# A change to a kernel

A Trainium2 kernel in Tile for eight cores. Each change is traced through the code before it is run; then its result is given, and at the end why.

## The inputs

From the reference program:

~~~python
kernel_name = 'mk_macaron_d1_jaxref_r4_8cde1e'
~~~

The reference program's inputs, by name, type and shape, before any split over the cores:

~~~text
L0_attn_x: bfloat16 [2, 2048, 256]
L0_attn_in_proj_w: bfloat16 [1024, 256]
L0_attn_conv_w: bfloat16 [512, 4]
L0_attn_conv_b: bfloat16 [512]
L0_attn_x_proj_w: bfloat16 [96, 512]
L0_attn_dt_proj_w: bfloat16 [512, 64]
L0_attn_dt_proj_b: bfloat16 [512]
L0_attn_A_log: bfloat16 [512, 16]
L0_attn_D: bfloat16 [512]
L0_attn_out_proj_w: bfloat16 [256, 512]
L0_attn_c_fc_w: bfloat16 [512, 256]
L0_attn_c_proj_w: bfloat16 [256, 512]
L0_ffn_gate_w: bfloat16 [8, 256]
L0_ffn_gate_b: bfloat16 [8]
L0_ffn_W1: bfloat16 [8, 256, 1024]
L0_ffn_b1: bfloat16 [8, 1024]
L0_ffn_W2: bfloat16 [8, 1024, 256]
L0_ffn_b2: bfloat16 [8, 256]
~~~

## The kernel

This version passes the check below. Parts that the changes do not touch are left out, as marked.

~~~python
from contextlib import ExitStack, contextmanager
import concourse.bass as bass
import concourse.tile as tile
from concourse import mybir
from concourse.kernels.custom_comms.mesh import (
    tile_mesh_allgather_device,
    tile_mesh_alltoall_device,
    tile_mesh_reducescatter_device,
)
from concourse.replica_groups import PhysicalAddress, get_dma_mask_from_physical, logical_to_physical_core_id
BF = mybir.dt.bfloat16
F32 = mybir.dt.float32
U32 = mybir.dt.uint32
I32 = mybir.dt.int32
I16 = mybir.dt.int16
ALU = mybir.AluOpType
AF = mybir.ActivationFunctionType
AX = mybir.AxisListType
G8 = [list(range(8))]
FRONT = [(0, 1), (0, 0), (1, 1), (1, 0)]
CAP = 640
NH = 10
LN_EPS = 1e-5
RMS_EPS = 1.1920928955078125e-07
def input_shard_spec():
    q = ("core_b", "hbm")
    a = ("core_a", "core_b", "hbm")
    return {
        "L0_attn_x": ("core_a", None, None),
        "L0_ffn_W1": (a, None, None),
        "L0_ffn_b1": (a, None),
        "L0_ffn_W2": (a, None, None),
        "L0_ffn_b2": (a, None),
        "L0_attn_dt_proj_w": (q, None),
        "L0_attn_dt_proj_b": (q,),
        "L0_attn_A_log": (q, None),
        "L0_attn_D": (q,),
    }
class K:
    def __init__(self, tc, ins, outs, es):
        self.tc, self.nc, self.ins, self.out = tc, tc.nc, ins, outs[0]
        self.cst = es.enter_context(tc.sbuf_pool(name="cst", bufs=1))
# ... lines 43 to 53 stand in the diff
            return self.pa.tile(shape, dt, name=f"psa{self.nt}", tag="a")
        return pool.tile(shape, dt, name=f"psb{self.nt}", tag="b")
    def setup(self):
        nc, ins, c = self.nc, self.ins, self.cst
        self.pid = nc.partition_id()
        self.b4 = (self.pid // 4) * 4
        self.q = self.pid % 4
        self.xin = c.tile([128, 4, 256], BF, name="xin")
        first = []
        for h in range(2):
            first.append(nc.sync.dma_start(out=self.xin[:, 2 * h:2 * h + 2, :],
                                           in_=ins["L0_attn_x"][0, bass.ds(self.q * 256 + h * 1024, 256), :]
                                           .rearrange("(k p) d -> p k d", p=128)))
        gw = c.tile([8, 256], BF, name="gw")
        nc.scalar.dma_start(out=gw[:], in_=ins["L0_ffn_gate_w"][:, :])
        self.gb = c.tile([128, 8], BF, name="gb")
        nc.scalar.dma_start(out=self.gb[:], in_=ins["L0_ffn_gate_b"][:].unsqueeze(0).to_broadcast([128, 8]))
        b1b = c.tile([8, 128], BF, name="b1b")
        nc.scalar.dma_start(out=b1b[:], in_=ins["L0_ffn_b1"][0].rearrange("(k p) -> k p", p=128))
        self.b2 = c.tile([128, 256], BF, name="b2")
        nc.scalar.dma_start(out=self.b2[:], in_=ins["L0_ffn_b2"][:, :].to_broadcast([128, 256]))
        self.W1 = c.tile([128, 2, 1024], BF, name="W1")
        d = nc.sync.dma_start(out=self.W1[:], in_=ins["L0_ffn_W1"][0].rearrange("(k p) f -> p k f", p=128))
        self.in_order(d, *first)
        self.first = first + [d]
        self.W2 = c.tile([128, 8, 256], BF, name="W2")
        d = nc.sync.dma_start(out=self.W2[:], in_=ins["L0_ffn_W2"][0].rearrange("(k p) d -> p k d", p=128))
        self.in_order(d, *first)
        self.ones = c.tile([128, 128], BF, name="ones")
        nc.vector.memset(self.ones[:], 1.0)
        self.zero = c.tile([128, 1024], BF, name="zero")
        nc.vector.memset(self.zero[:], 0.0)
        self.idf = c.tile([128, 128], F32, name="idf")
        nc.gpsimd.memset(self.idf[:], 1.0)
        nc.gpsimd.affine_select(out=self.idf[:], in_=self.idf[:], pattern=[[-1, 128]], compare_op=ALU.is_equal,
                                fill=0.0, base=0, channel_multiplier=1)
        io = c.tile([128, 128], I32, name="io_i")
        nc.gpsimd.iota(io[:], pattern=[[1, 128]], base=0, channel_multiplier=0)
        iop = c.tile([128, 1], I32, name="iop_i")
        nc.gpsimd.iota(iop[:], pattern=[[0, 1]], base=0, channel_multiplier=1)
        self.h128 = c.tile([128, NH], I16, name="h128")
        nc.gpsimd.iota(self.h128[:], pattern=[[128, NH]], base=0, channel_multiplier=0)
        self.U = c.tile([128, 128], BF, name="U")
        nc.gpsimd.affine_select(out=self.U[:], in_=self.zero[:, 0:128], pattern=[[1, 128]], compare_op=ALU.is_ge,
                                fill=-1.0, base=0, channel_multiplier=-1)
        self.idb = c.tile([128, 128], BF, name="idb")
        nc.vector.tensor_copy(self.idb[:], self.idf[:])
        self.iof = c.tile([128, 128], F32, name="iof")
        nc.vector.tensor_copy(self.iof[:], io[:])
        self.iop = c.tile([128, 1], F32, name="iop")
        nc.vector.tensor_copy(self.iop[:], iop[:])
        m32 = c.tile([128, 32], F32, name="m32f")
        nc.vector.reduce_sum(m32[:], self.idf[:].rearrange("p (j t) -> p t j", j=4), axis=AX.X)
        self.m32 = c.tile([128, 32], BF, name="m32")
        nc.vector.tensor_copy(self.m32[:], m32[:])
        self.blk = c.tile([128, 32], F32, name="blk")
        nc.vector.tensor_copy(self.blk[:].rearrange("p (b h g) -> p b h g", b=2, h=2),
                              self.iof[:, 1:33].rearrange("p (h b g) -> p b h g", b=2, h=2))
        self.ecol = c.tile([128, 1], F32, name="ecol")
        nc.vector.tensor_copy(self.ecol[:], self.iof[:, bass.ds(self.pid, 1)])
        p = self.ps([128, 3, 8], BF)
        for k in range(2):
            nc.tensor.transpose(p[:, k, :], gw[:, k * 128:(k + 1) * 128], self.idb[0:8, 0:8])
        nc.tensor.transpose(p[:, 2, :], b1b[:], self.idb[0:8, 0:8])
        self.gwT = {F32: c.tile([128, 3, 8], F32, name="gwT"), BF: c.tile([128, 3, 8], BF, name="gwTb")}
        nc.scalar.copy(self.gwT[BF][:], p[:])
        nc.scalar.copy(self.gwT[F32][:], p[:])
        self.b1 = self.gwT[F32][:, 2, :]
        p = self.ps([128, 8])
        for k in range(2):
            nc.tensor.matmul(p[:], self.ones[:], self.gwT[BF][:, k, :], start=(k == 0), stop=(k == 1))
        self.ngs = c.tile([128, 8], F32, name="ngs")
        nc.scalar.activation(self.ngs[:], p[:], AF.Copy, scale=-1.0)
        self.part = [self.dr.tile([4096, 256], BF, name=f"part{i}") for i in range(2)]
        self.xd = [self.dr.tile([4096, 256], BF, name=f"xd{i}") for i in range(2)]
        self.ri = [self.keep.tile([128, 2, 8, 4], F32, name=f"ri{i}", tag="ri") for i in range(2)]
        self.rp = [self.keep.tile([128, 2, 8, 4], F32, name=f"rp{i}", tag="rp") for i in range(2)]
        self.zeroed = {}
    def tr(self, dst, srcs, ev):
        nc = self.nc
        n, w = len(srcs), srcs[0].shape[0]
        rows = srcs[0].shape[1]
        p = self.ps([rows, n, w], BF)
        for i, s in enumerate(srcs):
            nc.tensor.transpose(p[:, i, :], s, self.idb[0:w, 0:w])
        if ev == "v":
            nc.vector.tensor_copy(dst, p[:])
        else:
            nc.scalar.copy(dst, p[:])
    def warm(self, n):
        p = self.ps([128, 512], pool=self.pb)
        for i in range(n):
            self.nc.tensor.matmul(p[:], self.idb[:], self.zero[:, 0:512], start=(i == 0), stop=(i == n - 1))
    def load_mamba(self):
        nc, ins = self.nc, self.ins
# ... lines 149 to 154 left out
        with nc.allow_non_contiguous_dma("small vectors"):
# ... lines 156 to 158 left out
            ld.dma_start(out=own[:, 16:17], in_=ins["L0_attn_dt_proj_b"][:].unsqueeze(1))
            ld.dma_start(out=own[:, 17:18], in_=ins["L0_attn_D"][:].unsqueeze(1))
# ... lines 161 to 167 left out
        nc, ins = self.nc, self.ins
# ... lines 169 to 175 left out
    def setup_mamba(self):
# ... lines 177 to 189 left out
        p = self.ps([128, 4, 96], BF)
        for m in range(4):
            nc.tensor.transpose(p[:, m, :], xpw[:, m * 128:(m + 1) * 128], self.idb[0:96, 0:96])
        for lo, hi, to in ((0, 64, 0), (80, 96, 64), (64, 80, 80)):
            nc.scalar.copy(self.xpT[:, :, to:to + hi - lo], p[:, :, lo:hi])
# ... lines 195 to 211 left out
    def scale_own(self, last):
# ... lines 213 to 219 left out
        nc.gpsimd.tensor_scalar(self.dt_b30[:], self.dt_b, -1.0, 30.0, ALU.mult, ALU.add)
        self.A = c.tile([128, 16], F32, name="A")
        nc.scalar.activation(self.A[:], so[:, 0:16], AF.Exp)
        nc.gpsimd.tensor_scalar(self.A[:], self.A[:], -1.0, None, ALU.mult)
        self.idD = c.tile([128, 128], BF, name="idD")
        nc.gpsimd.tensor_scalar(self.idD[:], self.idb[:], so[:, 17:18], None, ALU.mult)
    def scale_taps(self, m, last=None):
        nc, win = self.nc, self.w_win
        w = self.stg.tile([128, 4, 256], BF, name=f"wk4_{m}")
        for k in range(4):
            if m == 0:
                self.in_order(nc.gpsimd.tensor_scalar(w[:, k, :], win[:, m, :], self.sm[:, m, k:k + 1], None, ALU.mult),
# ... lines 232 to 274 left out
    def scope(self, name, **pools):
        old = {k: getattr(self, k, None) for k in pools}
        with ExitStack() as es:
            for k, n in pools.items():
                setattr(self, k, es.enter_context(self.tc.sbuf_pool(name=f"{name}_{k}", bufs=n, reuse_waits="tile")))
            yield
        for k, v in old.items():
            setattr(self, k, v)
    def route_logits(self, li, h, x):
# ... lines 284 to 286 left out
        for t in range(2):
            p = self.ps([128, 2, 128], dt)
            for k in range(2):
                nc.tensor.transpose(p[:, k, :], x[:, 2 * h + t, k * 128:(k + 1) * 128],
                                    self.idb[:] if li == 0 else self.idf[:])
            nc.scalar.copy(xT[:, t], p[:])
        return xT
    def route_mm(self, li, xT):
        nc = self.nc
        dt = BF if li == 0 else F32
        lp = self.ps([128, 2, 8])
# ... lines 298 to 302 left out
    def route_stats(self, li, h, x):
# ... lines 304 to 308 left out
        for t in range(2):
            nc.vector.tensor_scalar(gs[:, t, :], self.ngs[:], mv[:, t, 0:1], None, ALU.mult)
        self.rsqrt(rs[:], rs[:])
        return mv, rs, gs
    def route_shift(self, mv, rs, gs):
        for t in range(2):
            self.nc.vector.scalar_tensor_tensor(gs[:, t, :], gs[:, t, :], rs[:, t, :], self.gb[:], ALU.mult, ALU.add)
    def route_norm(self, li, h, x, mv, rs, eng):
        xnb = self.keep.tile([128, 2, 256], BF, name=f"xnb{li}{h}", tag=f"xnb{h}")
        def step(k):
            eng.tensor_scalar(xnb[:, k, :], x[:, 2 * h + k, :], mv[:, k, 0:1], rs[:, k, :],
                              ALU.subtract, ALU.mult)
        return xnb, [lambda k=k: step(k) for k in range(2)]
    def route_pick(self, li, h, lp, rs, gs, fill=()):
# ... lines 323 to 325 left out
        for t in range(2):
            nc.vector.scalar_tensor_tensor(lg[:, t, :], lp[:, t, :], rs[:, t, :], gs[:, t, :], ALU.mult, ALU.add)
# ... lines 328 to 336 left out
        nc.vector.tensor_tensor(ex[:], srt[:], srt[:, :, 0:1].to_broadcast([128, 2, 8]), ALU.subtract)
        nc.scalar.activation(ex[:], ex[:], AF.Exp)
        ri = self.keep.tile([128, 2, 2], F32, name=f"si{li}{h}", tag=f"si{h}")
# ... lines 340 to 346 left out
        nc.vector.tensor_tensor(rp[:], ex[:, :, 0:2], z[:].to_broadcast([128, 2, 2]), ALU.mult)
        return ri, rp
    def route_send(self, li, items):
        tc, xd = self.tc, self.xd[li]
        sends = [(self.ri[li][:, h], r[0][:].rearrange("p k c -> p (k c)"), "R p c -> S p R c") for h, r, _ in items]
        sends += [(self.rp[li][:, h], r[1][:].rearrange("p k c -> p (k c)"), "R p c -> S p R c") for h, r, _ in items]
        sends += [(xd[h * 2048:(h + 1) * 2048, :], xnb[:], "R p k d -> S (R k p) d") for h, _, xnb in items]
# ... lines 354 to 360 left out
    def expert_rows(self, li):
        nc, tc, wk, rot = self.nc, self.tc, self.ewk, self.erot
# ... lines 363 to 376 left out
        ct = self.ps([128, 2, 64])
# ... lines 378 to 381 left out
        for c in range(2):
            blocks = ct[:, 0, c * 32:(c + 1) * 32]
            nc.vector.tensor_tensor_scan(inc[:, c, :], self.ones[:, 0:32], blocks, float(c * CAP), ALU.mult, ALU.add)
# ... lines 385 to 388 left out
        for c in range(2):
            nc.vector.scalar_tensor_tensor(keep[:, c, :], pos[:, c, :], float((c + 1) * CAP), M[:, c, :],
                                           ALU.is_le, ALU.mult)
        pr = small("pr")
        for c in range(2):
            nc.gpsimd.tensor_tensor(by_token(pr[:, c, :]), rpv[:, :, :, :, c], by_token(keep[:, c, :]), ALU.mult)
        prob = small("prob", two=False)
        nc.gpsimd.tensor_tensor(prob[:], pr[:, 0, :], pr[:, 1, :], ALU.add)
        sl = small("sl")
        nc.vector.tensor_tensor(sl[:], pos[:], keep[:], ALU.mult)
        slot = small("slot", I16, two=False)
        nc.vector.scalar_tensor_tensor(slot[:], sl[:, 0, :], -1.0, sl[:, 1, :], ALU.add, ALU.add)
# ... lines 401 to 405 left out
        ohi = nc.vector.tensor_tensor(oh[:], hi[:].unsqueeze(2).to_broadcast([128, 32, NH]),
                                      self.h128[:].unsqueeze(1).to_broadcast([128, 32, NH]), ALU.is_equal)
        R = wk.tile([128, 32, 3, NH], BF, name=f"R{li}", tag="R")
        for j in range(2):
            sj = slice(16 * j, 16 * j + 16)
            nc.scalar.activation(R[:, sj, 0, :], oh[:, sj], AF.Copy, scale=self.iop[:])
            nc.gpsimd.tensor_tensor(R[:, sj, 1, :], oh[:, sj], self.blk[:, sj].unsqueeze(2).to_broadcast([128, 16, NH]),
                                    ALU.mult)
            nc.gpsimd.tensor_tensor(R[:, sj, 2, :], oh[:, sj], prob[:, sj].unsqueeze(2).to_broadcast([128, 16, NH]),
                                    ALU.mult)
# ... lines 416 to 418 left out
        inv = self.ps([128, 3, NH])
        for j in range(4):
            ohl = wk.tile([128, 128, 8], BF, name=f"ohl{li}{j}", tag=f"ohl{j}")
            nc.vector.tensor_tensor(ohl[:], lo[:, j * 8:(j + 1) * 8].unsqueeze(1).to_broadcast([128, 128, 8]),
# ... lines 423 to 432 left out
        nc.vector.scalar_tensor_tensor(tokf[:], sv[:, 1, :], 128.0, sv[:, 0, :], ALU.mult, ALU.add)
# ... lines 434 to 436 left out
        nc.vector.tensor_scalar(emp[:], tokf[:], 128.0, 16384.0, ALU.is_lt, ALU.mult)
        si = wk.tile([128, NH], U32, name=f"si{li}", tag="si")
        nc.vector.scalar_tensor_tensor(si[:], tokf[:], -128.0, emp[:], ALU.add, ALU.max)
        xg = wk.tile([128, NH, 256], BF, name=f"xg{li}", tag="xg")
        ga = [nc.gpsimd.indirect_dma_start(out=xg[:, h, :], out_offset=None, in_=xd[:, :],
                                           in_offset=bass.IndirectOffsetOnAxis(ap=gi[:, h:h + 1], axis=0))
# ... lines 443 to 450 left out
        def turn(ch):
            XT = rot.tile([128, 2, 256], BF, name=f"XT{li}_{ch}", tag="XT")
            p = self.ps([128, 2, 2, 128], BF)
# ... lines 454 to 458 left out
        def hidden(ch, XT):
            hm = rot.tile([128, 8, 256], BF, name=f"hm{li}_{ch}", tag="hm")
            for f in range(8):
                p = self.ps([128, 256], pool=self.pb)
# ... lines 463 to 470 left out
        def rows(ch, hm):
            for s in range(2):
# ... lines 473 to 475 left out
                p = self.ps([128, 256])
# ... lines 477 to 480 left out
                nc.vector.scalar_tensor_tensor(yb[:], p[:], sv[:, 2, h:h + 1], pb2[:], ALU.mult, ALU.add)
                sc = nc.gpsimd.indirect_dma_start(out=part[:, :],
                                                  out_offset=bass.IndirectOffsetOnAxis(ap=si[:, h:h + 1], axis=0),
# ... lines 484 to 487 left out
                self.scat.append(sc)
# ... lines 489 to 496 left out
    def combine(self, li, order, warm):
# ... lines 498 to 500 left out
        with tc.collective(replica_groups=G8, shared_outs=[r[:] for r in rcv], sems=4) as cc:
            inc = []
            for i, (h, k) in enumerate(order):
                inc.append(cc.remote_dma_broadcast_einops(rcv[i][:], pv[h, k], remote_sem=cc.sems[i],
# ... lines 505 to 509 left out
        def total(i, x, out):
            h, k = order[i]
            p = self.ps([128, 256], pool=self.pb)
            for r in range(8):
                nc.tensor.matmul(p[:], self.idb[:], rcv[i][:, r], start=(r == 0), stop=(r == 7))
            nc.vector.scalar_tensor_tensor(out[:, 2 * h + k, :], p[:], 0.5, x[:, 2 * h + k, :], ALU.mult, ALU.add)
        return total
    def mamba_tiles(self):
        nc, wk = self.nc, self.wk
# ... lines 519 to 522 left out
        self.BT = wk.tile([128, 2, 8, 16], BF, name="BT")
        self.D = [[], []]
        self.dtuT = wk.tile([128, 2, 8, 128], BF, name="dtuT")
# ... lines 526 to 529 left out
        self.Ba = [wk.tile([128, 8, 32], F32, name=f"Ba{h}") for h in range(2)]
# ... lines 531 to 534 left out
    def norm(self, h, t, x1, between=()):
        nc, wk = self.nc, self.wk
# ... lines 537 to 539 left out
        w = wk.tile([128, 2], F32, name=f"nw{b}")
# ... lines 541 to 545 left out
        nc.vector.tensor_scalar(w[:, 1:2], mv[:, 1:2], 1.0 + RMS_EPS, RMS_EPS * LN_EPS, ALU.mult, ALU.add)
        self.rsqrt(w[:], w[:])
        self.nw[b] = mv, w
    def scaled(self, h, t, x1):
        nc, b = self.nc, 2 * h + t
        mv, w = self.nw[b]
        xm = self.xm[b] = self.wk.tile([128, 256], BF, name=f"xm{b}")
        nc.vector.tensor_scalar(xm[:], x1[:, b, :], mv[:, 0:1], w[:, 1:2], ALU.subtract, ALU.mult)
    def normed(self, h, x1, x2):
        for b in (2 * h, 2 * h + 1):
            mv, w = self.nw[b]
            self.nc.gpsimd.tensor_scalar(x2[:, b, :], x1[:, b, :], mv[:, 0:1], w[:, 0:1], ALU.subtract, ALU.mult)
    def turn(self, h, t):
        nc, tc, wk, xm, xh = self.nc, self.tc, self.wk, self.xm[2 * h + t], self.xh
        p = self.ps([128, 2, 128], BF)
        for k in range(2):
            nc.tensor.transpose(p[:, k, :], xm[:, k * 128:(k + 1) * 128], self.idb[:])
        if t:
            hs = wk.tile([128, 6], BF, name=f"hs{h}")
            nc.scalar.copy(hs[:].rearrange("p (k c) -> p k c", k=2), p[:, :, 125:128])
        nc.vector.tensor_copy(xh[:, :, h, 3 + t * 128:131 + t * 128], p[:])
        if t:
            ha = self.ha[h] = wk.tile([128, 8, 6], BF, name=f"ha{h}")
            tile_mesh_allgather_device(tc, ha[:], hs[:], "R p c -> S p R c", replica_groups=G8)
    def halo(self, h):
        nc = self.nc
        nc.vector.tensor_copy(self.hal[:, :, 4 * h + 1:4 * h + 5, :],
                              self.ha[h][:].rearrange("p (b q) c -> p b q c", b=2))
        hv = self.hal[:].rearrange("p b n c -> p (b n) c")
        nc.vector.tensor_copy(self.xh[:, :, h, 0:3].unsqueeze(1),
                              hv[:, bass.ds((self.pid // 4) * 9 + (self.q + 4 * h), 1), :]
                              .rearrange("p o (k c) -> p o k c", k=2))
    def gates_mm(self, h, m2):
        nc, xh = self.nc, self.xh
        p = self.ps([128, 2, 256], pool=self.pb)
# ... lines 581 to 583 left out
                                 start=(k == 0), stop=(k == 1))
        self.zp[h, m2] = p
    def gates_act(self, h, m2):
        self.nc.scalar.activation(self.zs[h][:, 2 * m2:2 * m2 + 2, :], self.zp[h, m2][:], AF.Silu)
    def project(self, h, m):
        nc, xh, us = self.nc, self.xh, self.us[h]
        p = self.ps([128, 256])
        for j in range(4):
            for k in range(2):
                nc.tensor.matmul(p[:], self.WkT[:, m, j, k, :], xh[:, k, h, j:j + 256],
                                 start=(j == 0 and k == 0), stop=(j == 3 and k == 1))
        nc.scalar.activation(us[:, m, :], p[:], AF.Silu, bias=self.sm[:, m, 4:5])
        nc.vector.tensor_copy(us[:, 4 + m, :], us[:, m, :])
    def send(self, h):
        nc, tc, wk = self.nc, self.tc, self.wk
        us = self.us[h]
        p = self.ps([80, 256])
        for m in range(4):
            nc.tensor.matmul(p[:], self.xpT[:, m, 0:80], us[:, m, :], start=(m == 0), stop=(m == 3))
        xl = wk.tile([80, 256], BF, name=f"xl{h}")
        nc.vector.tensor_copy(xl[:], p[:])
        p = self.ps([128, 2, 16])
        for t in range(2):
            for m in range(4):
                nc.tensor.matmul(p[:, t, :], us[:, m, t * 128:(t + 1) * 128], self.xpT[:, m, 80:96],
                                 start=(m == 0), stop=(m == 3))
        bt = wk.tile([128, 32], F32, name=f"bt{h}")
        nc.vector.tensor_copy(bt[:], p[:].rearrange("p t s -> p (t s)"))
        ur, dl, Ba, cd = self.ur[h], self.dl[h], self.Ba[h], self.cd[h]
        with tc.collective(replica_groups=G8, shared_outs=[ur[:], dl[0:64], Ba[:], cd[:, :, :]], sems=4) as cc:
            n = [cc.remote_dma_broadcast_einops(dl[0:64], xl[0:64, :], remote_sem=cc.sems[0], repeat="R p t -> S p R t"),
                 cc.remote_dma_broadcast_einops(Ba[:], bt[:], remote_sem=cc.sems[1], repeat="R p t -> S p R t"),
                 cc.remote_dma_broadcast_einops(ur[:], us[:], remote_sem=cc.sems[2], rearrange="R p S t -> S p R t"),
                 cc.remote_dma_broadcast_einops(cd[:, :, :], xl[64:80, :], remote_sem=cc.sems[3],
                                                repeat="R p t -> S R p t")]
            for i, o in enumerate((dl[0:64], Ba[:], ur[:], cd[:, :, :])):
                cc.wait_inc(cc.sems[i], n[i], acquire=[o])
    def steps_a(self, h):
        nc = self.nc
        b1k = self.b4 * 256
# ... lines 624 to 630 stand in the diff
                nc.scalar.activation(m[:], p[:], AF.Relu, scale=-1.0, bias=self.dt_b30[:])
                nc.scalar.activation(m[:], m[:], AF.Exp, scale=-1.0, bias=self.c30[:])
            else:
                nc.vector.tensor_scalar(m[:], p[:], self.dt_b, 30.0, ALU.add, ALU.min)
                nc.scalar.activation(m[:], m[:], AF.Exp)
            nc.scalar.activation(m[:], m[:], AF.Ln, bias=1.0)
            self.sp.append((p, m))
    def steps_b(self, h):
        nc = self.nc
        b1k = self.b4 * 256
        urf = self.ur[h][:].rearrange("p r t -> p (r t)")
        self.dtu = dtu = []
        for t2 in range(2):
            sl = slice(h * 1024 + t2 * 512, h * 1024 + (t2 + 1) * 512)
            p, m = self.sp[t2]
            nc.vector.scalar_tensor_tensor(self.dt[:, sl], p[:], self.dt_b, m[:], ALU.add, ALU.max)
            dtu.append(self.rot2.tile([128, 512], BF, name=f"dtu{h}{t2}", tag="dtu"))
            (nc.gpsimd if h else nc.vector).tensor_tensor(dtu[t2][:], self.dt[:, sl],
                                                          urf[:, bass.ds(b1k + t2 * 512, 512)], ALU.mult)
# ... lines 650 to 667 stand in the diff
            nc.gpsimd.tensor_copy(self.BT[:, h].rearrange("p (r k) s -> p r (k s)", r=4),
                                  self.Ba[h][:, bass.ds(self.b4, 4), :])
        D = self.wk.tile([128, 8, 4, 32], BF, name=f"D{h}{sg}")
        self.last_D = nc.gpsimd.tensor_tensor(D[:], self.m32[:].unsqueeze(1).unsqueeze(1).to_broadcast([128, 8, 4, 32]),
                                self.BT[:, h, :, 4 * sg:4 * sg + 4].unsqueeze(3).to_broadcast([128, 8, 4, 32]),
                                ALU.mult)
        self.D[h].append(D)
    def decay(self, n, halves=None):
        h, s = n // 16, n % 16
        if n not in self.dA:
            self.dA[n] = self.rot.tile([128, 1024], F32, name=f"dA{n}", tag="dA")
# ... lines 679 to 700 stand in the diff
        for s in range(4):
            nc.sync.dma_start(out=Cb[:, s].rearrange("p (r t) -> p r t", r=4),
                              in_=self.cd[h][bass.ds(self.b4, 4), 4 * sg + s, :].unsqueeze(0)
                              .to_broadcast([128, 4, 256]))
    def collect(self, n, halves=(0, 1)):
        nc, h, s = self.nc, n // 16, n % 16
        if s == 0:
            self.yp[h] = [self.ps([128, 512], pool=self.pb) for _ in range(2)]
        if s == 1:
            urf = self.ur[h][:].rearrange("p r t -> p (r t)")
            for t2 in range(2):
                nc.tensor.matmul(self.yp[h][t2][:], self.idD[:], urf[:, bass.ds(self.b4 * 256 + t2 * 512, 512)],
                                 start=False, stop=False)
        for t2 in halves:
            nc.tensor.matmul(self.yp[h][t2][:], self.idb[:], self.g[n][:, t2 * 512:(t2 + 1) * 512],
                             start=(s == 0), stop=(s == 15))
            if s == 15:
                nc.scalar.copy(self.ys[:, bass.ds(self.b4 + 2 * t2, 2), :].rearrange("p r t -> p (r t)"),
                               self.yp[h][t2][:])
        if s == 15 and 1 in halves:
            yr = self.yr[h] = self.keep.tile([128, 8, 256], BF, name=f"yr{h}", tag="rcv0")
            tile_mesh_alltoall_device(self.tc, yr[:], self.ys[:], replica_groups=G8)
    def scan(self, hooks):
        nc = self.nc
        for n in range(32):
# ... lines 726 to 738 stand in the diff
            for sl in parts:
                dve = n in (2, 5, 8, 15, 30, 31)
                m = (nc.vector if dve else nc.gpsimd).tensor_tensor(g[:, sl], H[:, sl], self.Cb[gr][:, si, sl],
                                                                    ALU.mult)
                if not dve:
                    self.in_order(m, self.last_D)
            if n == 5:
# ... lines 746 to 754 stand in the diff
                hooks[n]()
        self.collect(29)
        self.collect(30)
        self.collect(31, (0,))
        self.collect(31, (1,))
    def back_gate(self, h):
        nc = self.nc
        yz = self.yz = self.wk.tile([128, 4, 256], BF, name=f"yz{h}", tag="yz")
        for t in range(2):
            sl = slice(t * 128, t * 128 + 128)
            nc.vector.tensor_tensor(yz[:, :, sl], self.yr[h][:, bass.ds(self.b4, 4), sl], self.zs[h][:, :, sl],
                                    ALU.mult)
    def pair(self, h, w, dt=F32):
        if h:
            return [self.ps([128, w], dt) for _ in range(2)]
        p = self.ps([128, 2, w], dt)
        return [p[:, 0], p[:, 1]]
    def back_split(self, h, x2):
        nc, wk = self.nc, self.wk
        x2 = x2[:, 2 * h:2 * h + 2]
        self.xhi[h] = wk.tile([128, 2, 256], BF, name=f"xhi{h}")
        self.xlo[h] = wk.tile([128, 2, 256], BF, name=f"xlo{h}")
        nc.scalar.copy(self.xhi[h][:], x2)
        nc.gpsimd.tensor_tensor(self.xlo[h][:], x2, self.xhi[h][:], ALU.subtract)
    def back_out(self, h):
        nc = self.nc
        p = self.po = self.pair(h, 256)
        for t in range(2):
            for x in (self.xhi[h], self.xlo[h]):
                nc.tensor.matmul(p[t][:], self.idb[:], x[:, t, :], start=(x is self.xhi[h]), stop=False)
            for m in range(4):
                nc.tensor.matmul(p[t][:], self.yz[:, m, t * 128:(t + 1) * 128], self.woT[:, m, :],
                                 start=False, stop=(m == 3))
    def back_turn(self, h):
        nc, wk = self.nc, self.wk
        xb = self.xb = wk.tile([128, 2, 256], BF, name=f"xb{h}", tag="xb")
        hT = self.hT = wk.tile([128, 2, 256], BF, name=f"hT{h}", tag="hT")
        for t in range(2):
            (nc.vector.tensor_copy if h and t else nc.scalar.copy)(xb[:, t], self.po[t][:])
        pT = self.pair(h, 256, BF)
        for t in range(2):
            for k in range(2):
                nc.tensor.transpose(pT[t][:, k * 128:(k + 1) * 128], xb[:, t, k * 128:(k + 1) * 128], self.idb[:])
            o, src = hT[:, :, t * 128:(t + 1) * 128], pT[t][:].rearrange("p (k c) -> p k c", k=2)
            (nc.vector.tensor_copy if h and t else nc.scalar.copy)(o, src)
# ... lines 800 to 807 left out
    def back_scale(self, h):
        nc = self.nc
        ms = self.ms = self.st.tile([128, 2, 1], F32, name=f"rms{h}", tag="rms")
        nc.vector.tensor_scalar(ms[:].rearrange("p t o -> p (t o)"), self.ss[:], 1.0 / 256, RMS_EPS, ALU.mult, ALU.add)
        nc.vector.reciprocal(ms[:], ms[:])
    def back_up(self, h, e2):
# ... lines 814 to 816 left out
        p = self.ps([128, 2, 256])
# ... lines 818 to 821 left out
        r = self.rot2.tile([128, 2, 256], BF, name=f"mr{h}{e2}", tag="mr")
        nc.scalar.activation(r[:], p[:], AF.Relu)
        o = self.hd[:, 2 * e2:2 * e2 + 2, :]
        if h:
            nc.vector.tensor_tensor(o, r[:], r[:], ALU.mult)
        else:
            nc.scalar.activation(o, r[:], AF.Square)
    def back_down(self, h):
        nc = self.nc
        p = self.po = self.pair(h, 256)
        for es in (((0, 1), (2, 3)) if h else (range(4),)):
            for t in range(2):
                for e in es:
                    nc.tensor.matmul(p[t][:], self.hd[:, e, t * 128:(t + 1) * 128], self.cpT[:, e, :],
                                     start=(e == 0), stop=(e == 3))
    def back_add(self, h, x1):
        for t in range(2):
            x = x1[:, 2 * h + t]
            self.nc.vector.scalar_tensor_tensor(x, self.po[t][:], self.ms[:, t, :], x, ALU.mult, ALU.add)
    def run(self, es):
        nc, tc = self.nc, self.tc
        nc.scalar.preload_act_table_set("natural_log_exp_and_others")
        x1 = self.keep.tile([128, 4, 256], F32, name="x1")
        x2 = self.keep.tile([128, 4, 256], F32, name="x2")
        xo = self.keep.tile([128, 4, 256], BF, name="xo")
        E = mybir.EngineType
        with tc.manual_schedule(engines={E.PE, E.Activation, E.DVE}):
            self.setup()
            with self.scope("ld", stg=1, wk=1):
                self.load_mamba()
                x = self.xin
                xT = [self.route_logits(0, h, x) for h in range(2)]
                lp = [self.route_mm(0, xT[h]) for h in range(2)]
                sv = [self.route_stats(0, h, x) for h in range(2)]
                for h in range(2):
                    self.route_shift(*sv[h])
                nm = [self.route_norm(0, h, x, *sv[h][:2], nc.vector) for h in range(2)]
                rt = [self.route_pick(0, 0, lp[0], *sv[0][1:]), self.route_pick(0, 1, lp[1], *sv[1][1:], nm[0][1])]
                self.warm(8)
                for f in nm[1][1]:
                    f()
                self.route_send(0, [(h, rt[h], nm[h][0]) for h in range(2)])
                self.scale_small()
                self.scale_taps(1)
                with self.scope("moe0", ewk=1, erot=3):
                    self.expert_rows(0)
                    total = self.combine(0, FRONT, 12)
            with self.scope("mb", wk=1, rot=3, rot2=2, rot4=5):
                self.mamba(total, x1, x2)
            fin = es.enter_context(self.scope("fin", wk=1, ewk=1, erot=3))
            self.xa = self.wk.tile([128, 8, 4, 256], BF, name="xa")
            nc.gpsimd.memset(self.xa[:], 0.0)
            self.expert_rows(1)
# ... lines 875 to 881 stand in the diff
            total(i, self.xin, x1)
            fill = [lambda: self.scaled(*FRONT[i - 1], x1), lambda: self.turn(*FRONT[i - 2])]
# ... lines 884 to 892 stand in the diff
                self.turn(*FRONT[3])
            if m == 1:
                for m2 in range(2):
                    self.gates_act(0, m2)
            if m == 2:
                self.halo(1)
        for m2 in range(2):
            self.gates_mm(1, m2)
        self.send(0)
        for m2 in range(2):
            self.gates_act(1, m2)
        for m in range(4):
            self.project(1, m)
        nc.scalar.preload_act_table_set("natural_log_exp_and_others")
        self.steps_a(0)
        self.send(1)
        self.warm(7)
        self.load_C(0)
        for sg in range(4):
            self.diag(0, sg)
# ... lines 913 to 918 stand in the diff
        r = {}
        def stats():
            r["s"] = self.route_stats(1, 0, x1)
            r["n"], fs = self.route_norm(1, 0, x1, *r["s"][:2], nc.gpsimd)
            for f in fs:
                f()
        def shift():
            self.route_shift(*r["s"])
        def turn():
            r["t"] = self.route_logits(1, 0, x1)
        def logits():
            r["l"] = self.route_mm(1, r["t"])
        def both(*fs):
            def f():
                for g in fs:
                    g()
            return f
        self.scan({
            2: lambda: self.diag(1, 2),
            6: lambda: self.steps_a(1),
            5: lambda: self.diag(1, 3),
            8: lambda: self.steps_b(1),
            10: lambda: self.steps_c(1),
            13: lambda: self.back_split(0, x2),
            14: lambda: self.back_split(1, x2),
            20: lambda: self.back_gate(0),
            21: lambda: self.back_out(0),
            22: lambda: self.back_turn(0),
            23: both(lambda: self.back_stats(0, x1), lambda: self.back_scale(0)),
            24: lambda: self.back_up(0, 0),
            26: lambda: self.back_up(0, 1),
            27: lambda: self.back_down(0),
            28: lambda: self.back_add(0, x1),
            29: both(turn, stats),
            30: both(logits, shift),
# ... lines 954 to 959 stand in the diff
        self.back_stats(1, x1)
        self.back_up(1, 0)
        self.back_up(1, 1)
        self.back_scale(1)
        self.back_down(1)
        self.back_add(1, x1)
        xT = self.route_logits(1, 1, x1)
        lp = self.route_mm(1, xT)
        self.warm(6)
        sv = self.route_stats(1, 1, x1)
        xnb, fs = self.route_norm(1, 1, x1, *sv[:2], nc.gpsimd)
        for f in fs:
            f()
        self.route_shift(*sv)
        self.route_send(1, [(1, self.route_pick(1, 1, lp, *sv[1:]), xnb)])
    def combine_out(self, x1, xo):
        nc, tc, xa = self.nc, self.tc, self.xa
        order = [(0, 0), (0, 1), (1, 0), (1, 1)]
        rcv = [self.keep.tile([128, 8, 256], BF, name=f"rcv1_{i}", tag=f"rcv{i}") for i in range(4)]
        pv = self.part[1][:, :].rearrange("(h s k p) d -> h k s p d", h=2, s=8, k=2)
        with tc.collective(replica_groups=G8, shared_outs=[r[:] for r in rcv] + [xa[:]], sems=9) as cc:
            inc = []
            for i, (h, k) in enumerate(order):
                inc.append(cc.remote_dma_broadcast_einops(rcv[i][:], pv[h, k], remote_sem=cc.sems[i], local_sem=cc.sems[8],
                                                          rearrange="R S p d -> S p R d"))
                self.after(cc.last_trigger, *self.scat)
            for i in range(4):
                cc.wait_inc(cc.sems[i], inc[i], acquire=[rcv[i][:]])
            cc.wait_inc(cc.sems[8], 64, acquire_for_writing=[self.part[1][:, :]])
            self.warm(10)
            for i in range(4):
                p = self.ps([128, 256], pool=self.pb)
                for r in range(8):
                    nc.tensor.matmul(p[:], self.idb[:], rcv[i][:, r], start=(r == 0), stop=(r == 7))
                nc.vector.scalar_tensor_tensor(xo[:, i, :], p[:], 0.5, x1[:, i, :], ALU.mult, ALU.add)
            for arm in tc.SwitchCoreId([mybir.EngineType.Pool], n=256):
                rank, base = arm.logical % 8, arm.logical - arm.logical % 8
                root = logical_to_physical_core_id(base, arm.node_id_4)
                at = PhysicalAddress.from_phys(root, node_id=arm.node_id_4)
# ... lines 999 to 1011 left out
def kernel(tc, ins, outs):
    with ExitStack() as es:
        K(tc, ins, outs, es).run(es)
~~~

## The check

Each version is built for the chip and then run in the instruction-level simulator with its race detector on. The run must end, and the outputs must be finite and agree with the reference within bounds. A version can fail by a data race, a semaphore race, a deadlock, NaN or inf, wrong values, a read of memory that it has not written, or a refusal by the build. The simulator fills memory that was never written with NaN and refuses most reads of bytes that still belong to an earlier tile. Tile gives a tile its slot at its first write; tiles of one tag take their slots in the order in which the code first writes them, while other ready work may be reordered; a deadlock over slots is found when the kernel is built.

## Change 1, to the kernel above

~~~diff
--- before.py
+++ after.py
@@ -43,11 +43,18 @@
         self.keep = es.enter_context(tc.sbuf_pool(name="keep", bufs=1))
         self.st = es.enter_context(tc.sbuf_pool(name="st", bufs=3))
         self.dr = es.enter_context(tc.tile_pool(name="dr", bufs=1, space=bass.MemoryType.DRAM))
-        self.pa = es.enter_context(tc.psum_pool(name="pa", bufs=4))
-        self.pb = es.enter_context(tc.psum_pool(name="pb", bufs=4))
+        self.banks = es.enter_context(ExitStack())
+        self.npsum = 0
+        self.psum(pa=4, pb=4)
         self.nt = 0
         self.last_exp = None
         self.silus = []
+    def psum(self, **pools):
+        self.banks.close()
+        self.npsum += 1
+        for k, n in pools.items():
+            setattr(self, k, self.banks.enter_context(
+                self.tc.psum_pool(name=f"{k}{self.npsum}", bufs=n, reuse_waits="tile")))
     def ps(self, shape, dt=F32, pool=None):
         self.nt += 1
         if pool is None:
@@ -624,7 +631,7 @@
         dlf = self.dl[h][0:64].rearrange("p r t -> p (r t)")
         self.sp = []
         for t2 in range(2):
-            p = self.ps([128, 512], pool=self.pb if h else None)
+            p = self.ps([128, 512])
             nc.tensor.matmul(p[:], self.dtT[:, 0, :], dlf[:, bass.ds(b1k + t2 * 512, 512)], start=True, stop=True)
             m = self.rot2.tile([128, 512], F32, name=f"spm{h}{t2}", tag="spm")
             if h:
@@ -650,18 +657,13 @@
     def steps_c(self, h):
         nc, dtu = self.nc, self.dtu
         for t2 in range(2):
-            if h == 0 and t2 == 0:
-                self.decay(0, (0,))
             p = self.ps([128, 4, 128], BF)
             for c in range(4):
                 nc.tensor.transpose(p[:, c, :], dtu[t2][:, c * 128:(c + 1) * 128], self.idb[:])
-            (nc.scalar.copy if h or t2 == 0 else nc.vector.tensor_copy)(self.dtuT[:, h, t2 * 4:(t2 + 1) * 4, :], p[:])
-            if h == 0 and t2 == 0:
-                self.decay(0, (1,))
-                self.inputs(0, 0)
-            if h == 0 and t2 == 1:
-                for i in range(1, 8):
-                    self.inputs(0, i, split=True)
+            nc.scalar.copy(self.dtuT[:, h, t2 * 4:(t2 + 1) * 4, :], p[:])
+            if h == 0:
+                self.decay(0, (t2,))
+                self.inputs(0, (t2,))
     def diag(self, h, sg):
         nc = self.nc
         if sg == 0:
@@ -679,22 +681,16 @@
         for lo, hi in [(t2 * 512, t2 * 512 + 512) for t2 in halves] if halves else [(0, 1024)]:
             self.nc.scalar.activation(self.dA[n][:, lo:hi], self.dt[:, h * 1024 + lo:h * 1024 + hi], AF.Exp,
                                       scale=self.A[:, s:s + 1])
-    def inputs(self, gr, i, split=False):
-        nc = self.nc
-        h, sg, cq, j = gr // 4, gr % 4, i // 4, i % 4
-        if i == 0:
-            self.dB[gr] = self.rot2.tile([128, 4, 8, 4, 32], BF, name=f"dB{gr}", tag="dB")
-        D = self.D[h][sg]
-        p = self.ps([128, 4, 4, 32])
-        for c in range(4):
-            nc.tensor.matmul(p[:, c], self.dtuT[32 * j:32 * j + 32, h, cq * 4 + c, :],
-                             D[32 * j:32 * j + 32, cq * 4 + c, :, :], start=True, stop=True,
-                             tile_position=(32 * j, 0))
-        o, src = self.dB[gr][:, :, cq * 4:cq * 4 + 4, j, :], p[:].rearrange("p c s t -> p s c t")
-        if split and j % 2:
-            nc.vector.tensor_copy(o, src)
-        else:
-            nc.scalar.copy(o, src)
+    def inputs(self, n, halves=(0, 1)):
+        nc, h, s = self.nc, n // 16, n % 16
+        if n not in self.b:
+            self.b[n] = self.pd.tile([128, 8, 4, 32], F32, name=f"b{n}", tag="d")
+        for t2 in halves:
+            for c in range(4 * t2, 4 * t2 + 4):
+                for j in range(4):
+                    r = slice(32 * j, 32 * j + 32)
+                    nc.tensor.matmul(self.b[n][:, c, j, :], self.dtuT[r, h, c, :], self.D[h][s // 4][r, c, s % 4, :],
+                                     start=True, stop=True, tile_position=(32 * j, 0))
     def load_C(self, gr):
         nc, h, sg = self.nc, gr // 4, gr % 4
         Cb = self.Cb[gr] = self.rot2.tile([128, 4, 1024], BF, name=f"Cb{gr}", tag="Cb")
@@ -726,13 +722,16 @@
             h, s, gr, si = n // 16, n % 16, n // 4, n % 4
             if si == 0 and gr < 7:
                 self.load_C(gr + 1)
-            if n + 1 < 32 and n + 1 not in self.dA:
-                self.decay(n + 1)
+            for m in (n + 1, n + 2):
+                if m < 32 and m not in self.dA:
+                    self.decay(m)
+            if n + 1 < 32:
+                self.inputs(n + 1)
             H = self.rot4.tile([128, 1024], BF, name=f"H{n}", tag="H")
             g = self.g[n] = self.rot4.tile([128, 1024], BF, name=f"g{n}", tag="g")
-            b = self.dB[gr][:, si].rearrange("p c j t -> p (c j t)")
+            b = self.b[n][:].rearrange("p c j t -> p (c j t)")
             init = self.hl[:, s:s + 1] if h else 0.0
-            parts = [slice(0, 512), slice(512, 1024)] if n == 31 else [slice(0, 1024)]
+            parts = [slice(0, 512), slice(512, 1024)] if n in (0, 31) else [slice(0, 1024)]
             for sl in parts:
                 sc = nc.vector.tensor_tensor_scan(H[:, sl], self.dA[n][:, sl], b[:, sl],
                                                   H[:, 511:512] if sl.start else init, ALU.mult, ALU.add)
@@ -746,9 +745,6 @@
                 self.zero_part(1, sc)
             if h == 0:
                 self.in_order(nc.gpsimd.tensor_copy(self.hl[:, s:s + 1], H[:, 1023:1024]), self.last_D)
-            if gr < 7:
-                for i in ((0, 1, 2), (3, 4, 5), (6, 7), ())[si]:
-                    self.inputs(gr + 1, i)
             if n >= 3:
                 self.collect(n - 3)
             if n in hooks:
@@ -875,7 +871,7 @@
         self.combine_out(x1, xo)
     def mamba(self, total, x1, x2):
         nc = self.nc
-        self.zp, self.ha, self.yr, self.yp, self.dA, self.dB, self.Cb, self.g = {}, {}, {}, {}, {}, {}, {}, {}
+        self.zp, self.ha, self.yr, self.yp, self.dA, self.b, self.Cb, self.g = {}, {}, {}, {}, {}, {}, {}, {}
         self.xm, self.nw, self.xhi, self.xlo = {}, {}, {}, {}
         self.mamba_tiles()
         for i, (h, t) in enumerate(FRONT):
@@ -884,9 +880,9 @@
             self.norm(h, t, x1, fill[:min(i, 2)])
         for m2 in range(2):
             self.gates_mm(0, m2)
+        self.halo(0)
         self.scaled(*FRONT[3], x1)
         self.turn(*FRONT[2])
-        self.halo(0)
         for m in range(4):
             self.project(0, m)
             if m == 0:
@@ -913,6 +909,7 @@
         for sg in range(2):
             self.diag(1, sg)
         self.steps_b(0)
+        self.psum(pa=2, pb=2, pd=2)
         self.steps_c(0)
         for h in range(2):
             self.normed(h, x1, x2)
@@ -954,6 +951,7 @@
         })
         self.warm(7)
         self.route_send(1, [(0, self.route_pick(1, 0, r["l"], *r["s"][1:]), r["n"])])
+        self.psum(pa=4, pb=4)
         self.back_gate(1)
         self.back_out(1)
         self.back_turn(1)
~~~

### Trace

1. The hunks, in order.
 - `__init__` and `psum`: PSUM pools sit on their own stack `self.banks` and can be closed and reopened under other names, with `reuse_waits="tile"`.
 - `steps_a`: `p` moves from `pb` (for h=1) to `pa`, tag "a".
 - `steps_c`: the calls to `inputs` and `decay` are rearranged, and the dtuT copies all go to ScalarE.
 - `inputs`: the result stays in PSUM as `self.b[n]`, a [128, 8, 4, 32] F32 tile of pool `pd`, tag "d"; `dB` and its evacuation copies go.
 - `scan`: `decay` runs two ahead, `inputs(n + 1)` is issued per step, the operand `b` is in PSUM, and n=0 is split into two parts.
 - Old `inputs` calls after the scan: removed.
 - `mamba`: `self.b = {}`; `halo(0)` moves before `turn(*FRONT[2])`; `psum(pa=2, pb=2, pd=2)` comes before `steps_c(0)`.
 - After the scan: `psum(pa=4, pb=4)`.

2. PSUM space. One `b` tile is 8·4·32·4 = 4096 bytes per partition, which is two banks. The middle layout takes 2 + 2 + 2·2 = 8 banks, and the outer ones take 4 + 4 = 8. Both equal the limit exactly and fit.

3. Does a PSUM tile live across a pool close? At the first switch the `sp` tiles of `steps_a(0)` have had their last read in `steps_b(0)`, and `zp` was consumed by `gates_act`. At the second, `yp[1]` was copied out in `collect(31, (1,))`, and `r["l"]` has been passed to `route_pick` on the line before. No printed later read names an old tile.

4. Can two `pa` slots deadlock the ordered queues? Hook 6 (`steps_a(1)`) fills both with `p` for t2=0 and 1. `inputs` now uses `pd` and `collect` uses `pb`, so nothing printed asks for tag "a" until hook 8 reads both in `steps_b(1)`. Hook 10 takes two again. At 21, `back_out(0)` takes one tile (the pair for h=0 is one tile); at 22, `back_turn` takes another; `back_up(0, 0)` comes at 24, after `back_stats` at 23, whose body is left out. No cycle appears in the printed lines.

5. `pb` with two slots: `yp[0]` is made by `collect(0)` at n=3 and released by `collect(15)` at n=18; `yp[1]` starts at n=19. `warm(7)` comes after `collect(31, (1,))`. Two slots suffice.

6. `pd` and `dA` slots. At n=0, `b[0]` exists and `inputs(1)` takes slot two. At n=1, `inputs(2)` needs the slot of `b[0]`, whose scan was issued in trip 0. At n=15, `inputs(16)` waits for scan 14, already issued. At n=31 nothing is requested. For `dA` with rot=3, trip n holds n, n+1 and n+2; `decay(n+2)` waits on scan n-1, already issued. These close by program order of the emission.

7. Are the sources written in time? `inputs(16)` at n=15 reads `dtuT[:, 1]`, written by hook 10, and `D[1][0]`, from the `diag(1, sg)` loop before `steps_b(0)`. `D[1][2]` and `D[1][3]` come at hooks 2 and 5. `decay(16)` runs at n=14 and reads `dt` from hook 8. `decay(0, (t2,))` reads `dt` from `steps_b(0)`. All have earlier writers.

8. `halo(0)` moved up. `ha[0]` is made by `turn(0, 1)`, which is `FRONT[0]`, run in the fill of trip i=2. `halo(0)` writes `hal` rows 1 to 4 and reads row q, with row 0 initialised in lines left out, as before. It does not need `turn(*FRONT[2])`, which belongs to h=1. `project(0, m)` still follows it, so this move is harmless.

9. Layout. The old order was `dB[:, s, c, j, t]`; the new is `b[n][:, c, j, :]` for fixed s, flattened as "c j t". The right operand `D[h][s // 4][r, c, s % 4, :]` is the same slice with 32 columns. Values agree, now in F32. `tensor_tensor_scan` reads `dA` from SBUF and `b` from PSUM, so only one tensor input is in PSUM, which VectorE allows. The split at n=0 takes `H[:, 511:512]` for its second half, a correct seed.

10. Does `start=True` on every matmul destroy neighbours in the bank? It clears written-bits but not data, and no matmul accumulates onto another here. The stored values survive.

11. Which row tile writes which bank? The old loop fixed `j` for one tile `p` of 4·4·32·4 = 2048 bytes, so the bank of each such tile was written, as that tile, only by `tile_position=(32 * j, 0)` with one `j`; the next `j` had another tile. The new innermost loop is `for j in range(4)` with output `self.b[n][:, c, j, :]`. For c=0, the byte ranges are j=0: 0–127, j=1: 128–255, j=2: 256–383, j=3: 384–511, all in bank 0 of the tile and on all 128 partitions. c=0..3 fill bank 0 and c=4..7 bank 1. So row tiles 0, 32, 64 and 96 write one bank, back to back.

12. Does anything order them? They are consecutive on TensorE, with no wait on each other. The Trainium skill's TensorE page says matmuls in different row groups run concurrently, starting about 4 ns apart. Its PSUM page says different row tiles may not access one bank at the same time, that software must synchronise them, and that such writes into one bank and quadrant raise `PSUM_COLLISION` at four or more fp32 columns. Each matmul here writes 32 columns. Tile gives two TensorE instructions queue order only, which it documents as insufficient across row tiles. Disjoint columns do not help, since the bank is one RAM. In-order completion does not separate the overlapping writes either.

13. First occurrence: `inputs(0, (0,))` in `steps_c(0)`, c=0, j=0 then j=1. It repeats for every c and all 32 steps, so it does not depend on an unlucky schedule.

14. Weighing: pool lifetimes, slots, layout and the moved halo all hold in the printed lines. The remaining fault is the bank shared by four row tiles, met before the first scan. The uncertainty is whether the check's detector models row-tile concurrency and whether unseen builder lines add order. The forecast is a race report as a PSUM bank conflict between matmuls of `inputs`.

Verdict before the run: it fails with a data race (chance of passing: 24 in 100).

### Result

The version failed with a data race.

~~~text
concourse.bass_interp.WorkerRaceCondition: Worker process crashed during simulation: 1 (exit code 1), 2 (exit code 1), 4 (exit code 1), 5 (exit code 1), 6 (exit code 1), 8 (exit code 1)
Worker 1 raised bass_rust.PsumBankConflict: PSUM bank conflict (core 0): PE WRITE(b0_1393) and the earlier PE WRITE(b0_1393) both use PSUM bank 4, partitions 0-31, and nothing orders them: the earlier instruction is PE instruction #976 and engine PE is only synchronized with PE instructions through #974. PSUM collision: two Tensor Engine matmuls from different row tiles (stationary operands at SBUF partitions 0 and 32, tiling mode 32x128) write the same PSUM bank quadrant (partitions 0-127 and 0-127) without ordering. The PE array runs different row tiles of one tiling mode concurrently; on tr [cut]
Prior Instruction I-1394 :  PE Matmult wait:S[Pool_88]>=32 out=[dt.float32@b0_1393_set:[[1024, 128], [1, 32]]] in=[dt.bfloat16@D00_1355_set:[[1024, 32], [1, 32]], dt.bfloat16@dtuT_1022_set:[[2048, 32], [1, 128]]] start_tensor_calc=True stop_tensor_calc=True tile_size=(32, 128) tile_position=(0, 0) ldweights=False  layer=timed_kernel
Current Instruction I-1395 :  PE Matmult out=[dt.float32@b0_1393_set+32:[[1024, 128], [1, 32]]] in=[dt.bfloat16@D00_1355_set+32768:[[1024, 32], [1, 32]], dt.bfloat16@dtuT_1022_set+65536:[[2048, 32], [1, 128]]] start_tensor_calc=True stop_tensor_calc=True tile_size=(32, 128) tile_position=(32, 0) ldweights=False  layer=timed_kernel
Prior Instruction Traceback:
File "kernel.py", line 1012, in kernel
K(tc, ins, outs, es).run(es)
File "kernel.py", line 866, in run
self.mamba(total, x1, x2)
File "kernel.py", line 913, in mamba
self.steps_c(0)
File "kernel.py", line 666, in steps_c
self.inputs(0,
~~~

## Trying a fix

Steps 11 to 13 found this fault. The current instruction I-1395 has `tile_position=(32, 0)` and the prior I-1394 `(0, 0)`: j=1 and j=0 of c=0 in `inputs(0, (0,))`, both in PSUM bank 4 of `b0_1393`. PE is ordered only through #974, the prior is #976.

~~~diff
--- before.py
+++ after.py
@@ -530,5 +530,6 @@
         self.BT = wk.tile([128, 2, 8, 16], BF, name="BT")
         self.D = [[], []]
-        self.dtuT = wk.tile([128, 2, 8, 128], BF, name="dtuT")
+        self.dtuT = wk.tile([128, 2, 4, 8, 128], BF, name="dtuT")
+        nc.gpsimd.memset(self.dtuT[:], 0.0)
         self.us = [wk.tile([128, 8, 256], BF, name=f"us{h}") for h in range(2)]
         self.zs = [wk.tile([128, 4, 256], BF, name=f"zs{h}") for h in range(2)]
@@ -661,5 +662,7 @@
             for c in range(4):
                 nc.tensor.transpose(p[:, c, :], dtu[t2][:, c * 128:(c + 1) * 128], self.idb[:])
-            nc.scalar.copy(self.dtuT[:, h, t2 * 4:(t2 + 1) * 4, :], p[:])
+            for j in range(4):
+                r = slice(32 * j, 32 * j + 32)
+                nc.scalar.copy(self.dtuT[r, h, j, t2 * 4:(t2 + 1) * 4, :], p[r])
             if h == 0:
                 self.decay(0, (t2,))
@@ -689,7 +692,6 @@
             for c in range(4 * t2, 4 * t2 + 4):
                 for j in range(4):
-                    r = slice(32 * j, 32 * j + 32)
-                    nc.tensor.matmul(self.b[n][:, c, j, :], self.dtuT[r, h, c, :], self.D[h][s // 4][r, c, s % 4, :],
-                                     start=True, stop=True, tile_position=(32 * j, 0))
+                    nc.tensor.matmul(self.b[n][:, c, j, :], self.dtuT[:, h, j, c, :],
+                                     self.D[h][s // 4][:, c, s % 4, :], start=True, stop=True)
     def load_C(self, gr):
         nc, h, sg = self.nc, gr // 4, gr % 4
~~~

Every matmul of `inputs` now spans all 128 rows, so no two row tiles meet in a bank. Zeros outside the 32 rows of block j keep the sums, and `b` stays in PSUM in its contiguous order. `dtuT` grows from 4 to 16 KiB per partition, less than the 16 KiB that the two `dB` slots gave back. The remaining risk is a second fault in the pool switches or slots that the early stop hid. Chance of passing: 77 in 100.

The patched version passed the check.

The run confirms that `b` may stay in PSUM, and no slot or pool fault appeared behind the first; it was not run on a chip. The patch cures the fault. It gives up the overlap of row tiles: each matmul spans all 128 rows, 96 of them zeros. `dtuT` takes 12 KiB more per partition, and each call of `steps_c` needs eight ScalarE copies into it instead of two. No hunk was tested alone.

## Why change 1 failed

The deciding rule stands in the Trainium skill's PSUM page and in the message: different row tiles of one tiling mode must not write one bank and quadrant unordered, even at disjoint columns. In the kernel before the change each `p = self.ps([128, 4, 4, 32])` filled one bank and had one fixed `j`, so within one tile no bank was shared by two row tiles. A chip would be harmed: that page measured error 1004 for such writes at four or more fp32 columns, and these have 32.

The trace in hindsight. Steps 11 to 13 hold and decided the case. The result settles the doubt in step 14 over whether the detector models row-tile concurrency. Step 4 left the body of `back_stats` open, and step 8 took row 0 of `hal` as initialised in lines left out. The patched version keeps both the two `pa` slots and the moved `halo(0)`, and it passed, so neither was a second fault.

To carry over. When matmuls at several row `tile_position` values are regrouped into a larger PSUM tile, list which row tiles write each 2 KiB bank. Give each bank and quadrant one row tile of a tiling mode, or find a wait or an explicit drain between different ones, since Tile's queue order on TensorE does not separate them.
